# A change to a kernel

A Trainium2 kernel in raw Bass. Each change is traced through the code before it is run; then its result is given, and at the end why.

## The inputs

From the reference program:

~~~python
kernel_name = 'mk_vit_tower_postln_d1_tok_img768_r4_ded6db'
~~~

The reference program's inputs, by name, type and shape:

~~~text
x: float32 [64, 3, 224, 224]
L0_tok_Wp: float32 [192, 768]
L0_tok_bp: float32 [192]
L0_attn_bias: float32 []
L0_attn_Wq: float32 [192, 192]
L0_attn_bq: float32 [192]
L0_attn_Wk: float32 [192, 192]
L0_attn_bk: float32 [192]
L0_attn_Wv: float32 [192, 192]
L0_attn_bv: float32 [192]
L0_attn_Wo: float32 [192, 192]
L0_attn_bo: float32 [192]
L0_ffn_slots: float32 [64, 192]
L0_ffn_scale: float32 [64]
L0_ffn_fc1_weight: float32 [64, 192, 768]
L0_ffn_fc1_bias: float32 [64, 768]
L0_ffn_fc2_weight: float32 [64, 768, 192]
L0_ffn_fc2_bias: float32 [64, 192]
L0_ffn_norm_weight: float32 [192]
~~~

## The kernel

This version passes the check below. Parts that the changes do not touch are left out, as marked.

~~~python
from contextlib import ExitStack
from collections import namedtuple
import concourse.bass as bass
from concourse import mybir
F32 = mybir.dt.float32
BF16 = mybir.dt.bfloat16
ALU = mybir.AluOpType
ACT = mybir.ActivationFunctionType
AX_X = mybir.AxisListType.X
NB, NTOK, D = 64, 196, 192
PATCH = 768
HEADS, HD = 12, 16
NS, F = 64, 768
TT = 2
TP = NTOK // TT
KT = 2
KP = D // KT
# ... lines 18 to 23 left out
PARTS = 3
Q_STACK, K_STACK = (0, 0, 0, 1, 1, 2), (0, 1, 2, 0, 1, 0)
STACK = len(Q_STACK) * HD
EPS = 1e-5
BANK = 512
SBUF_WORDS = 53200
NPAIR = NS // 2
At = namedtuple("At", "n half par")
def nxt(b):
    return At(b.n + 1, b.half + b.par % 2, (b.par + 1) % 2)
def prv(b):
    return At(b.n - 1, b.half - 1 + b.par % 2, (b.par + 1) % 2)
def at(n):
    return At(n, n // 2, n % 2)
def later(b, n):
# ... lines 39 to 46 stand in the diff
LOWEST = -3.4028234e38
Ringed = namedtuple("Ringed", "n half par turn ring")
def ringed(i, u):
    return Ringed(RING * i + u, 2 * i + u // 2, u % 2, i + u // RING, u % RING)
class Step:
    def __init__(self, i, u):
        self.i, self.u = i, u
    def has(self, lag):
        return not isinstance(self.i, int) or 0 <= RING * self.i + self.u - lag < NPAIR
    def back(self, lag):
        return ringed(self.i, self.u - lag)
def route(engine, step):
    for n in range(-1, 2 * RING):
        step(Step(n // RING, n % RING))
    with engine.Fori(2, NPAIR // RING - 1) as i:
        for u in range(RING):
            step(Step(i, u))
    for u in range(RING + 4):
        step(Step(NPAIR // RING - 1, u))
class Layout:
    def __init__(self, arena, start):
        self.arena, self.at = arena, start
    def take(self, parts, *dims):
# ... lines 70 to 72 left out
        ap = self.arena[0:parts, self.at:self.at + size]
# ... lines 74 to 80 left out
    def take_bf16(self, parts, *dims):
# ... lines 82 to 86 left out
        return self.take(parts, size // 2).bitcast(BF16).rearrange(
            f"p ({' '.join(names)}) -> p {' '.join(names)}", **kw)
def vit_tower(nc, x, wp, bp, attn_bias, wqk, bqk, wv, bv, wo, bo, slots, scale, w1, w2, b2,
              norm_w, norm_c, ident_d, out):
    qk_dram = nc.dram_tensor("qk_parts", (2, MT, PARTS, 128, NTOK), BF16, kind="Internal").ap()
    lc_dram = nc.dram_tensor("logit_coefficients", (NB, NTOK), F32, kind="Internal").ap()
    y2_dram = nc.dram_tensor("slot_outputs", (NPAIR, 2, NB, D), F32, kind="Internal").ap()
    with ExitStack() as ctx:
        def sem(name):
            return ctx.enter_context(nc.semaphore(name))
        arena = ctx.enter_context(nc.sbuf_tensor("arena", [128, SBUF_WORDS], F32))
        psum = ctx.enter_context(nc.psum_tensor("psum", [128, 8 * BANK], F32))
        def bank(i, n=1):
# ... lines 100 to 104 left out
        bp_c = keep.take(128, 2)
        nw_c = keep.take(KP, KT)
        bqk_c = keep.take(128, MT)
        slwT = keep.take(KP, KT, NS)
# ... lines 109 to 117 left out
        y_words, c_words, w_words = KT * NB * NS, NPAIR * NTOK, 2 * KT * F + 2 * FK * D
        big_at = SBUF_WORDS - (y_words + c_words + 2 * w_words)
        big = Layout(arena, big_at)
        comb = big.take(128, NPAIR, NTOK)
        yT = big.take(KP, KT, NB, NS)
        w_at = big.at
        w1_s, w2_s = [], []
        for _ in range(2):
            w1_s.append(big.take(KP + 1, 2, 2, KT, F // 2))
            w2_s.append(big.take(128, 2, FK, D))
        assert tab.at <= big_at
        p1 = Layout(arena, big_at)
        xs = [p1.take(128, PK, NTOK) for _ in range(2)]
        wp_s = p1.take(128, PK, D)
        wqk_s = p1.take(KP, KT, MT * 128)
        wv_s = p1.take(KP, KT, D)
        wo_s = p1.take(128, 2, D)
        hT = [p1.take(KP, KT, NTOK) for _ in range(2)]
        parts = [p1.take_bf16(128, n, PARTS, NTOK) for n in (2, 1)]
        rest = [p1.take(128, n, NTOK) for n in (2, 1)]
        stacks = [[p1.take_bf16(STACK, HEADS, NTOK) for _ in range(2)] for _ in range(2)]
        vz = [p1.take(TP, TT, PAIRS * 4, HD) for _ in range(2)]
        sig = p1.take(TP, PAIRS, 2, TT, NTOK)
        aT = p1.take(128, 2, NTOK)
# ... lines 142 to 152 left out
        hT2 = [p2.take(KP, 2, KT, NTOK) for _ in range(2)]
        lcb = [p2.take(128, NTOK) for _ in range(2)]
        zs = [p2.take(128, NTOK) for _ in range(2)]
        pt = [p2.take(128, NTOK) for _ in range(2)]
# ... lines 157 to 164 left out
        yst = [p3.take(KP + 1, KT, 2, NB) for _ in range(2)]
# ... lines 166 to 170 left out
        cst = [p4.take(128, NTOK) for _ in range(RING)]
# ... lines 172 to 175 left out
        sd4, rs4, nm4 = ([p4.take(TP, 4) for _ in range(RING)] for _ in range(3))
        assert p4.at <= w_at
        ps_sc = [bank(0, 2).rearrange("p (h n) -> p h n", h=2), bank(2, 2).rearrange("p (h n) -> p h n", h=2)]
        ps_av, ps_x, ps_y, ps_z = bank(4), bank(5), bank(6), bank(7)
        def tiles(b, p, n):
            return b[0:p, 0:2 * n].rearrange("p (t n) -> p t n", t=2)
        const_in = sem("const_in")
        x_in = [sem("x_in0"), sem("x_in1")]
        (tok_done, hT_ready, qk01_done, qk2_done, qk01_high, qk2_high, qk01_rest, qk2_rest, qk01_mid, qk2_mid, qk01_parts,
         qk2_parts, v_done, v_ready, tr_done,
         hb_ready, sc_done, sig_done, av_done, aT_ready, o_done, r_ready, st_ready, mv_ready, u_ready,
         ss_ready, kept) = (sem(n) for n in (
             "tok_done", "hT_ready", "qk01_done", "qk2_done", "qk01_high", "qk2_high", "qk01_rest", "qk2_rest", "qk01_mid",
# ... lines 189 to 195 stand in the diff
            "tables_dve", "tables_act", "slT_done", "slwT_ready"))
        lcT_done, lcT_ready, lc_out = sem("lcT_done"), sem("lcT_ready"), sem("lc_out")
        lc_in = [sem("lc_in0"), sem("lc_in1")]
        h1_ready = [sem("h1_ready0"), sem("h1_ready1")]
        (h1_kept, hT2_done, hT2_ready, lg_done, zs_ready, nmt_ready, zr_done, mx_ready, zm_ready,
         ez_ready, sm_ready, rc_ready, en_ready, pt_ready, rzt_ready, pn_ready, d_done, dr_ready, e_done,
         comb_ready, y_done, ys_ready, yT_done, yT_ready) = (sem(n) for n in (
             "h1_kept", "hT2_done", "hT2_ready", "lg_done", "zs_ready", "nmt_ready", "zr_done",
             "mx_ready", "zm_ready", "ez_ready", "sm_ready", "rc_ready", "en_ready", "pt_ready",
             "rzt_ready", "pn_ready", "d_done", "dr_ready", "e_done", "comb_ready", "y_done", "ys_ready",
             "yT_done", "yT_ready"))
        w1_in = [[sem(f"w1_in{q}_{half}") for half in range(2)] for q in range(2)]
        w2_in = [[sem(f"w2_in{q}_{half}") for half in range(2)] for q in range(2)]
        b2_in, y2_biased = sem("b2_in"), sem("y2_biased")
        (yst_ready, ones_set, fc1_half, fc1_done, hid_ready, hidT_done, hidT_ready, fc2_half, fc2_done,
         y2_ready) = (sem(n) for n in (
             "yst_ready", "ones_set", "fc1_half", "fc1_done", "hid_ready", "hidT_done", "hidT_ready",
             "fc2_half", "fc2_done", "y2_ready"))
        y2_out = [sem("y2_out0"), sem("y2_out1")]
        y2_in = [sem(f"y2_in{u}") for u in range(RING)]
        (cst_ready, cm_done, rf_ready, st4_ready, mv4_ready, sd4_ready, rs4_ready, nm4_ready, ob_ready) = (
            sem(n) for n in ("cst_ready", "cm_done", "rf_ready", "st4_ready", "mv4_ready", "sd4_ready",
                             "rs4_ready", "nm4_ready", "ob_ready"))
        out_done = [sem(f"out_done{u}") for u in range(RING)]
        consts = [
            (wp_s, wp), (bp_c, bp), (wqk_s, wqk), (bqk_c, bqk),
# ... lines 222 to 225 left out
        for tile, row in ((bv_b, bv), (bo_b, bo), (nw_b, norm_w)):
            for t in range(TT):
                consts.append((tile[:, t, :], row.rearrange("(a d) -> a d", a=1).to_broadcast([TP, D])))
        CONSTS = 16 * len(consts)
# ... lines 230 to 232 left out
        def _(sp):
# ... lines 234 to 237 left out
            def restack(b, fresh=False):
                for w, made in ((0, qk01_parts), (1, qk2_parts)):
                    if w == 0 and not fresh:
                        sp.wait_ge(stack_in[b.par], 16 * 2 * len(Q_STACK) * b.half)
                    sp.wait_ge(made, b.n + 1)
                    sp.dma_start(qk_dram[b.par, (0, 2)[w]:(2, MT)[w]].rearrange("m c p n -> p (m c) n"),
                                 parts[w].rearrange("p m c n -> p (m c) n")).then_inc(parts_out[w], 16)
                if not fresh:
# ... lines 246 to 248 left out
                for w, order in ((0, Q_STACK), (1, K_STACK)):
                    src = qk_dram[b.par].rearrange("m c (w f h) n -> c w f m (h n)", w=2, f=HD)
                    for i, part in enumerate(order):
                        sp.dma_start(stacks[w][b.par][HD * i:HD * (i + 1)].rearrange("p (m h) n -> p m (h n)", m=MT),
                                     src[part, w]).then_inc(stack_in[b.par], 16)
            for n in range(2):
                sp.dma_start(xs[n], x[n]).then_inc(x_in[n], 16)
                for tile, src in (consts[0:4] if n == 0 else consts[4:]):
                    sp.dma_start(tile, src).then_inc(const_in, 16)
            def step(b, more=True, fresh=False):
                if more:
                    load_x(nxt(nxt(b)))
                restack(b, fresh)
            step(at(0), fresh=True)
            step(at(1), fresh=True)
            with sp.Fori(1, NB // 2 - 1) as i:
                step(At(2 * i, i, 0))
                step(At(2 * i + 1, i, 1))
            step(at(NB - 2), more=False)
            step(at(NB - 1), more=False)
            def load_w1(j):
                for half, used in enumerate((fc1_half, fc1_done)):
                    if later(j, 2):
                        sp.wait_ge(used, j.n - 1)
                    sp.dma_start(w1_s[j.par][:, half].rearrange("p s k f -> p s (k f)"),
                                 w1[bass.ds(2 * j.n, 2), half].rearrange("s p k f -> p s (k f)")
                                 ).then_inc(w1_in[j.par][half], 16)
            def load_w2(j):
                for half, used in enumerate((fc2_half, fc2_done)):
                    if later(j, 2):
                        sp.wait_ge(used, j.n - 1)
                    ks = slice(half * (FK // 2), (half + 1) * (FK // 2))
                    sp.dma_start(w2_s[j.par][:, :, ks, :].rearrange("p s k d -> p s (k d)"),
                                 w2[bass.ds(2 * j.n, 2), :, ks, :].rearrange("s p k d -> p s (k d)")
                                 ).then_inc(w2_in[j.par][half], 16)
# ... lines 284 to 287 left out
            def load_lc(p):
                if later(p, 2):
                    sp.wait_ge(zs_ready, p.n - 1)
                for u in range(2):
                    sp.dma_start(lcb[p.par][NS * u:NS * u + NS, :],
                                 lc_dram[bass.ds(2 * p.n + u, 1), :].to_broadcast([NS, NTOK])
# ... lines 294 to 301 left out
            with sp.Fori(1, NPAIR // 2) as i:
                load_lc(At(2 * i, i, 0))
                load_lc(At(2 * i + 1, i, 1))
# ... lines 305 to 311 left out
            def step(j, w1_too=True):
                ahead = nxt(nxt(j))
                if w1_too:
                    load_w1(nxt(ahead))
                load_w2(ahead)
                store_y2(j)
            with sp.Fori(0, NPAIR // 2 - 2) as i:
                step(At(2 * i, i, 0))
                step(At(2 * i + 1, i, 1))
            step(at(NPAIR - 4))
            step(at(NPAIR - 3), w1_too=False)
# ... lines 323 to 328 left out
            def load_y2(i):
                if later(i, RING):
# ... lines 331 to 337 left out
            with sp.Fori(1, NPAIR // RING) as i:
                for u in range(RING):
                    load_y2(ringed(i, u))
            for s in out_done:
                sp.wait_ge(s, 16 * (NPAIR // RING))
        @block.tensor
        def _(pe):
            mm, tr = nc.tensor.matmul, nc.tensor.transpose
            def tok(b, part):
                if part == 0:
                    if b.par == 0:
                        for landed in x_in:
                            pe.wait_ge(landed, 16 * (b.half + 1))
                    if later(b, 2):
# ... lines 352 to 357 stand in the diff
                            mm(ps_x[64 * u:64 * u + 64, NTOK:2 * NTOK], wp_s[:, k, 128:D], xs[u][:, k, :],
                               start=k == 0, stop=k == PK - 1)
                ks = range(PK) if b.par == 0 else range(part * (PK // 2), (part + 1) * (PK // 2))
                if b.par == 1 or part == 1:
                    for k in ks:
                        last = mm(ps_x[:, 0:NTOK], wp_s[:, k, 0:128], xs[b.par][:, k, :],
                                  start=k == 0, stop=k == PK - 1)
                if part == 1:
                    last.then_inc(tok_done, 1)
            def qk_tiles(b, tiles_in, bankap, done):
                for i, m in enumerate(tiles_in):
                    for k in range(KT):
                        last = mm(bankap[:, i * NTOK:(i + 1) * NTOK], wqk_s[:, k, m * 128:(m + 1) * 128],
                                  hT[b.par][:, k, :], start=k == 0, stop=k == KT - 1)
                last.then_inc(done, 1)
            def qk01(b):
                pe.wait_ge(hT_ready, b.n + 1)
                if later(b, 3):
                    pe.wait_ge(r_ready, b.n - 2)
                elif b.n == 1:
                    pe.wait_ge(qk01_rest, 1)
                qk_tiles(b, (0, 1), ps_y, qk01_done)
            def qk2(b):
                if later(b, 2):
                    pe.wait_ge(hb_ready, b.n)
                elif b.n == 1:
                    pe.wait_ge(qk2_rest, 1)
                qk_tiles(b, (2,), ps_z, qk2_done)
            def by_token(lhs, w, bankap, done):
                o = tiles(bankap, TP, D)
                for t in range(TT):
                    for k in range(KT):
                        last = mm(o[:, t, :], lhs[:, k, t * TP:(t + 1) * TP], w[:, k, :],
                                  start=k == 0, stop=k == KT - 1)
# ... lines 392 to 397 stand in the diff
            def h_transposed1(b):
                pe.wait_ge(qk2_rest, max(b.n + 1, 2) if isinstance(b.n, int) else b.n + 1)
                if not later(b, 2) and b.n == 1:
                    pe.wait_ge(hb_ready, 1)
                o = tiles(ps_z, TP, D)
                for t in range(TT):
                    for k in range(KT):
                        last = tr(o[:, t, k * KP:(k + 1) * KP], hT[b.par][:, k, t * TP:(t + 1) * TP],
                                  ident[0:KP, 0:KP])
                last.then_inc(tr_done, 1)
            def scores(b, g, first=False):
                if g == 0:
                    pe.wait_ge(stack_in[b.par], 16 * 2 * len(Q_STACK) * (b.half + 1))
                if not (first and g < 2):
                    pe.wait_ge(sig_done, 6 * b.n + g - 1)
                q_st, k_st = stacks[0][b.par], stacks[1][b.par]
                for a in range(2):
                    h = 2 * g + a
                    for t in range(TT):
                        last = mm(ps_sc[g % 2][0:TP, a, t * NTOK:(t + 1) * NTOK],
                                  k_st[:, h, t * TP:(t + 1) * TP], q_st[:, h, :],
                                  start=True, stop=True)
                last.then_inc(sc_done, 1)
            def attend(b, half, first=False):
                pe.wait_ge(sig_done, 6 * b.n + (4, 6)[half])
                if half == 0:
                    pe.wait_ge(v_ready, b.n + 1)
                    if not first:
                        pe.wait_ge(aT_ready, b.n)
                def strip(c, g, a, t, start, stop):
                    vt = vz[b.par][:, t, 4 * g + 2 * a:4 * g + 2 * a + 2, :]
                    return mm(ps_av[32 * c:32 * c + 32, half * NTOK:(half + 1) * NTOK],
                              vt.rearrange("p a f -> p (a f)"), sig[:, g, a, t, :], start=start, stop=stop)
                if half == 0:
                    for a in range(2):
                        for t in range(TT):
                            for c in range(STRIPS):
                                last = strip(c, c, a, t, a == 0 and t == 0, a == 1 and t == TT - 1)
                else:
                    for t in range(TT):
                        for c in range(STRIPS):
                            last = strip(c, STRIPS + c // 2, c % 2, t, t == 0, t == TT - 1)
                last.then_inc(av_done, 1)
            def o_proj(b):
                pe.wait_ge(aT_ready, b.n + 1)
                pe.wait_ge(qk01_rest, min(b.n + 3, NB) if isinstance(b.n, int) else b.n + 3)
                by_token(aT, wo_s, ps_y, o_done)
            def step(b, first=False, project_next=True, value_next=True):
                ahead = nxt(nxt(b))
                scores(b, 0, first)
                if not first:
                    attend(prv(b), 1)
                if value_next:
                    values(nxt(b))
                scores(b, 1, first)
                if value_next:
                    h_transposed1(nxt(b))
                if project_next:
                    tok(ahead, 0)
                scores(b, 2)
                if project_next:
                    tok(ahead, 1)
                scores(b, 3)
                if not first:
# ... lines 462 to 471 stand in the diff
                for part in range(2):
                    tok(at(n), part)
                qk01(at(n))
                qk2(at(n))
            values(at(0))
            h_transposed1(at(0))
            step(at(0), first=True)
            with pe.Fori(0, NB // 2 - 2) as i:
                step(At(2 * i + 1, i, 1))
                step(At(2 * i + 2, i + 1, 0))
            step(at(NB - 3))
            step(at(NB - 2), project_next=False)
            step(at(NB - 1), project_next=False, value_next=False)
            attend(at(NB - 1), 1)
            o_proj(at(NB - 1))
            pe.wait_ge(r_ready, NB)
# ... lines 488 to 491 left out
            for k in range(KT):
                last = tr(ps_y[0:KP, k * NS:(k + 1) * NS], slot_sq[:, k * KP:(k + 1) * KP], ident[0:NS, 0:NS])
            last.then_inc(slT_done, 1)
            pe.wait_ge(slwT_ready, 1)
            def h_transposed(p):
                for s in h1_ready:
                    pe.wait_ge(s, p.n + 1)
                if later(p, 1):
                    pe.wait_ge(hT2_ready, p.n)
                for u in range(2):
                    o = tiles(bank(u), KP, NTOK)
                    for k in range(KT):
                        for t in range(TT):
                            last = tr(o[:, k, t * TP:(t + 1) * TP], h1s[p.ring][:, u, t, k * KP:(k + 1) * KP],
                                      ident[0:TP, 0:TP])
                last.then_inc(hT2_done, 1)
            def logits(p):
                pe.wait_ge(hT2_ready, p.n + 1)
                if later(p, 1):
                    pe.wait_ge(zs_ready, p.n)
                for k in range(KT):
                    for u in range(2):
                        last = mm(bank(2)[NS * u:NS * u + NS, 0:NTOK], slwT[:, k, :], hT2[p.par][:, u, k, :],
                                  start=k == 0, stop=k == KT - 1)
                last.then_inc(lg_done, 1)
            def logit_rows(p):
                pe.wait_ge(zs_ready, p.n + 1)
                if later(p, 1):
# ... lines 520 to 523 left out
            def weights_transposed(p):
                pe.wait_ge(pn_ready, p.n + 1)
                if later(p, 1):
# ... lines 527 to 531 left out
                if later(p, 1):
# ... lines 533 to 536 left out
            def slot_inputs(p):
                pe.wait_ge(dr_ready, p.n + 1)
                if later(p, 1):
# ... lines 540 to 545 left out
            def y_transposed(p):
                pe.wait_ge(ys_ready, p.n + 1)
                if later(p, 1):
                    pe.wait_ge(yT_ready, p.n)
                for k in range(KT):
                    last = tr(bank(7)[0:KP, 2 * NS * k:2 * NS * (k + 1)], ys[p.par][:, k * KP:(k + 1) * KP], ident)
# ... lines 552 to 561 left out
            def fc1(j, fresh=False):
                pe.wait_ge(yst_ready, j.n + 1)
                if not fresh:
                    pe.wait_ge(hid_ready, j.n - 1)
                for half in range(2):
                    pe.wait_ge(w1_in[j.par][half], 16 * (j.half + 1))
                    for k in range(KT):
                        K = KP + 1 if k == KT - 1 else KP
                        for s in range(2):
                            last = mm(bank(2 * j.par + half)[64 * s:64 * s + 64, 0:F // 2],
                                      yst[j.par][0:K, k, s, :],
                                      w1_s[j.par][0:K, half, s, k, :],
                                      start=k == 0, stop=k == KT - 1)
                    last.then_inc((fc1_half, fc1_done)[half], 1)
            def hidden_transposed(j):
                pe.wait_ge(hid_ready, j.n + 1)
                if later(j, 1):
# ... lines 579 to 582 left out
            def fc2(j):
                pe.wait_ge(hidT_ready, j.n + 1)
                if later(j, 1):
                    pe.wait_ge(y2_ready, j.n)
                for half in range(2):
                    pe.wait_ge(w2_in[j.par][half], 16 * (j.half + 1))
                    for k in range(half * (FK // 2), (half + 1) * (FK // 2)):
# ... lines 590 to 592 left out
                    last.then_inc((fc2_half, fc2_done)[half], 1)
            def expert(j, last=False, fresh=False):
                hidden_transposed(j)
                if not last:
                    fc1(nxt(j), fresh)
                fc2(j)
            fc1(at(0), fresh=True)
            expert(at(0), fresh=True)
            with pe.Fori(0, NPAIR // 2 - 1) as i:
                expert(At(2 * i + 1, i, 1))
                expert(At(2 * i + 2, i + 1, 0))
            expert(at(NPAIR - 1), last=True)
            def combine(i):
                pe.wait_ge(y2_biased, i.n + 1)
                pe.wait_ge(cst_ready, i.n + 1)
                if later(i, RING):
# ... lines 609 to 619 left out
            with pe.Fori(1, NPAIR // RING) as i:
                for u in range(RING):
                    combine(ringed(i, u))
        @block.scalar
        def _(act):
            fn = nc.scalar.activation
            def sigmoid(b, g, first=False):
                act.wait_ge(sc_done, 6 * b.n + g + 1)
                if not first:
                    act.wait_ge(av_done, 2 * b.n + g // STRIPS - 1)
                fn(sig[:, g].rearrange("p a t n -> p a (t n)"), ps_sc[g % 2][0:TP, :, 0:TT * NTOK],
                   ACT.Sigmoid, bias=abias, scale=float(D) ** -0.5).then_inc(sig_done, 1)
            def h_out(b):
# ... lines 633 to 645 stand in the diff
                    act.wait_ge(parts_out[w], 16 * b.n)
                for i in range((2, 1)[w]):
                    m = 2 * w + i
# ... lines 649 to 679 stand in the diff
            fn(slot_s[:, 1:2], slot_s[:, 0:1], ACT.Sqrt).then_inc(tables_act, 1)
            act.wait_ge(tables_dve, 7)
            fn(lcoef, tmp, ACT.Sqrt).then_inc(tables_act, 1)
            fn(ssu, ssu, ACT.Sqrt).then_inc(tables_act, 1)
            def normalise(p):
                if later(p, 4):
                    act.wait_ge(y_done, p.n - 3)
                    act.wait_ge(h1_kept, p.n - 3)
                for t in range(TT):
                    row = bass.ds(4 * p.n + t, 1)
                    last = fn(h1s[p.ring][:, 0, t, :], res[:, row, :].rearrange("p a d -> p (a d)"),
                              ACT.Identity, bias=nmr[:, row], scale=rstd[:, row])
                last.then_inc(h1_ready[0], 1)
            def hT2_out(p):
                act.wait_ge(hT2_done, p.n + 1)
                if later(p, 2):
                    act.wait_ge(lg_done, p.n - 1)
                fn(hT2[p.par].rearrange("p u k n -> p u (k n)"),
                   bank(0, 2).rearrange("p (u n) -> p u n", u=2)[0:KP, :, 0:KT * NTOK],
                   ACT.Identity).then_inc(hT2_ready, 1)
            def exp_slots(p):
                act.wait_ge(zm_ready, p.n + 1)
                fn(ez[p.par], ez[p.par], ACT.Exp).then_inc(ez_ready, 1)
            def exp_tokens(p):
                act.wait_ge(nmt_ready, p.n + 1)
                if later(p, 2):
                    act.wait_ge(d_done, p.n - 1)
                fn(pt[p.par], zs[p.par], ACT.Exp, bias=nmt[p.par], accum_out=zt[p.par]).then_inc(pt_ready, 1)
            def comb_out(p):
                act.wait_ge(e_done, p.n + 1)
                fn(comb[:, bass.ds(p.n, 1), :].rearrange("p a n -> p (a n)"),
                   bank(5)[:, 0:NTOK], ACT.Copy).then_inc(comb_ready, 1)
            def y_out(p):
                act.wait_ge(y_done, p.n + 1)
                if later(p, 2):
                    act.wait_ge(yT_done, p.n - 1)
                fn(ys[p.par], bank(6)[:, 0:D], ACT.Copy).then_inc(ys_ready, 1)
            def yT_out(p):
                act.wait_ge(yT_done, p.n + 1)
                for k in range(KT):
                    last = fn(yT[:, k, bass.ds(2 * p.n, 2), :].rearrange("p u s -> p (u s)"),
                              bank(7)[0:KP, 2 * NS * k:2 * NS * (k + 1)], ACT.Copy, scale=nw_c[:, k:k + 1])
# ... lines 722 to 729 left out
            def gelu(j):
                act.wait_ge(fc1_done, j.n + 1)
                if later(j, 1):
                    act.wait_ge(hidT_done, j.n)
                fn(hid.rearrange("p (h f) -> p h f", h=2),
# ... lines 735 to 737 left out
            with act.Fori(0, NPAIR // 2 - 1) as i:
                gelu(At(2 * i + 1, i, 1))
                gelu(At(2 * i + 2, i + 1, 0))
            gelu(at(NPAIR - 1))
            def root(i):
                act.wait_ge(mv4_ready, i.n + 1)
                fn(sd4[i.ring], mv4[i.ring][:, :, 1], ACT.Sqrt, bias=eps_c).then_inc(sd4_ready, 1)
            def final(i):
                act.wait_ge(nm4_ready, i.n + 1)
                if later(i, RING):
                    act.wait_ge(out_done[i.ring], 16 * i.turn)
                for t in range(4):
                    last = fn(ob[i.ring][:, t, :], rf[i.ring][:, t, :], ACT.Identity,
                              bias=nm4[i.ring][:, t:t + 1], scale=rs4[i.ring][:, t:t + 1])
# ... lines 752 to 758 left out
            with act.Fori(1, NPAIR // RING - 1) as i:
# ... lines 760 to 764 left out
                final(ringed(NPAIR // RING - 1, u - 1))
            final(ringed(NPAIR // RING - 1, RING - 1))
        @block.gpsimd
        def _(pool):
            copy = nc.gpsimd.tensor_copy
            nc.gpsimd.memset(eps_c, EPS)
            for v in vz:
                last = nc.gpsimd.memset(v, 0.0)
            last.then_inc(vz_zero, 1)
            def keep_rows(b):
                pool.wait_ge(r_ready, b.n + 1)
                copy(res[:, bass.ds(2 * b.n, 2), :], rt[b.par]).then_inc(kept, 1)
                pool.wait_ge(mv_ready, b.n + 1)
# ... lines 778 to 802 stand in the diff
                        pool.wait_ge(s, RING * i + u + 1)
                    copy(res[:, bass.ds(2 * TT * (RING * i + u), 2 * TT), :],
                         h1s[u].rearrange("p u t d -> p (u t) d")).then_inc(h1_kept, 1)
            pool.wait_ge(yT_ready, NPAIR)
            pool.wait_ge(comb_ready, NPAIR)
            pool.wait_ge(h1_kept, NPAIR)
            for n, y in enumerate(yst):
                nc.gpsimd.memset(y[KP:KP + 1], 1.0).then_inc(ones_set, 1)
                pool.wait_ge(ones_set, n + 1)
            def stage_y(j, fresh=False):
                if not fresh:
                    pool.wait_ge(fc1_done, j.n - 1)
                for k in range(KT):
                    last = copy(yst[j.par][0:KP, k], yT[:, k, :, bass.ds(2 * j.n, 2)].rearrange("p b s -> p s b"))
# ... lines 817 to 819 left out
            with pool.Fori(1, NPAIR // 2) as i:
                stage_y(At(2 * i, i, 0))
                stage_y(At(2 * i + 1, i, 1))
            def stage_c(i):
                if later(i, RING):
                    pool.wait_ge(cm_done, i.n - RING + 1)
                copy(cst[i.ring], comb[:, bass.ds(i.n, 1), :].rearrange("p a n -> p (a n)")).then_inc(cst_ready, 1)
# ... lines 827 to 833 left out
            with pool.Fori(1, NPAIR // RING) as i:
                for u in range(RING):
                    stage_c(ringed(i, u))
        @block.vector
        def _(dve):
            v = nc.vector
            def rests(b, w):
                done, ready = (qk01_high, qk2_high)[w], (qk01_rest, qk2_rest)[w]
                dve.wait_ge(done, b.n + 1)
                if later(b, 1):
                    dve.wait_ge((qk01_parts, qk2_parts)[w], b.n)
                for i in range((2, 1)[w]):
                    m = 2 * w + i
                    last = v.scalar_tensor_tensor(out=rest[w][:, i, :],
                                                  in0=(ps_y, ps_z)[w][:, i * NTOK:(i + 1) * NTOK],
# ... lines 849 to 854 stand in the diff
                                ).then_inc((qk01_parts, qk2_parts)[w], 1)
            def v_out(b):
                dve.wait_ge(v_done, b.n + 1)
                if later(b, 2):
                    dve.wait_ge(av_done, 2 * b.n - 2)
                dst = vz[b.par].rearrange("p t (g a) f -> p (t g) a f", a=4)[:, :, 0:4:3, :]
                v.tensor_tensor(dst, ps_x[0:TP, 0:TT * D].rearrange("p (g a f) -> p g a f", a=2, f=HD),
                                bv_b.rearrange("p t (g a f) -> p (t g) a f", a=2, f=HD),
# ... lines 863 to 880 stand in the diff
                last.then_inc(st_ready, 1)
                apart(dve, vz_zero, 1)
                dve.wait_ge(st_ready, b.n + 1)
                for t in range(TT):
                    last = v.bn_aggr(mvt[b.par][:, t, :], st[:, t, :])
                last.then_inc(mv_ready, 1)
                dve.wait_ge(mv_ready, b.n + 1)
                for t in range(TT):
                    last = v.scalar_tensor_tensor(out=ut[:, t, :], in0=rt[b.par][:, t, :],
                                                  scalar=mvt[b.par][:, t, 0:1], in1=nw_b[:, t, :],
                                                  op0=ALU.subtract, op1=ALU.mult)
                last.then_inc(u_ready, 1)
                dve.wait_ge(u_ready, b.n + 1)
                for t in range(TT):
                    last = v.tensor_tensor_reduce(out=ut[:, t, :], in0=ut[:, t, :], in1=ut[:, t, :], scale=1.0,
                                                  scalar=0.0, op0=ALU.mult, op1=ALU.add,
# ... lines 897 to 926 stand in the diff
            with dve.Fori(1, NB // 2 - 2) as i:
                step(At(2 * i + 1, i, 1))
                step(At(2 * i + 2, i + 1, 0))
# ... lines 930 to 936 stand in the diff
                made[0] += 1
                ins.then_inc(tables_dve, 1)
                dve.wait_ge(tables_dve, made[0])
            def rooted(n):
                dve.wait_ge(tables_act, n)
            dve.wait_ge(kept, 3 * NB)
            table(v.tensor_scalar(tmp, mv[:, :, 1], EPS, None, ALU.add))
            table(v.tensor_tensor_reduce(out=slot_sq, in0=slot_rows, in1=slot_rows, scale=1.0, scalar=0.0,
                                         op0=ALU.mult, op1=ALU.add, accum_out=slot_s[:, 0:1]))
            rooted(1)
            table(v.reciprocal(rstd, lcoef))
            table(v.scalar_tensor_tensor(out=nmr, in0=mv[:, :, 0], scalar=-1.0, in1=rstd, op0=ALU.mult,
                                         op1=ALU.mult))
# ... lines 950 to 968 left out
            for k in range(KT):
                last = v.tensor_scalar(slwT[:, k, :], ps_y[0:KP, k * NS:(k + 1) * NS], nw_c[:, k:k + 1], None,
                                       ALU.mult)
            last.then_inc(slwT_ready, 1)
            def normalise(p):
                if later(p, 4):
# ... lines 975 to 981 left out
            def logits_waits(p):
                dve.wait_ge(lg_done, p.n + 1)
                dve.wait_ge(lc_in[p.par], 32 * p.half + 32)
                if later(p, 2):
                    dve.wait_ge(zr_done, p.n - 1)
                    dve.wait_ge(pt_ready, p.n - 1)
            def logits_out(p):
                v.tensor_tensor_reduce(out=zs[p.par], in0=bank(2)[:, 0:NTOK], in1=lcb[p.par], scale=1.0,
# ... lines 990 to 993 left out
            def slot_max(p):
# ... lines 995 to 998 left out
                if later(p, 2):
# ... lines 1000 to 1018 left out
            def dispatch_rows(p):
                dve.wait_ge(d_done, p.n + 1)
                if later(p, 2):
# ... lines 1022 to 1033 left out
            def hidden_out(j):
                dve.wait_ge(hidT_done, j.n + 1)
                if later(j, 1):
# ... lines 1037 to 1039 left out
            def y2_rows(j, fresh=False):
                dve.wait_ge(fc2_done, j.n + 1)
                if not fresh:
                    dve.wait_ge(y2_out[j.par], 16 * j.half)
                v.tensor_copy(y2o[j.par], bank(6)[:, 0:D]).then_inc(y2_ready, 1)
            def expert(j, fresh=False):
                hidden_out(j)
                y2_rows(j, fresh)
            expert(at(0), True)
            expert(at(1), True)
            with dve.Fori(1, NPAIR // 2) as i:
                expert(At(2 * i, i, 0))
                expert(At(2 * i + 1, i, 1))
            def pair(i, first=False, last=False):
                if not last:
                    dve.wait_ge(cm_done, i.n + 1)
                    if later(i, RING):
# ... lines 1057 to 1061 left out
                if not first:
# ... lines 1063 to 1070 left out
                if not first:
# ... lines 1072 to 1074 left out
                if not last:
                    apart(dve, vz_zero, 1)
# ... lines 1077 to 1081 left out
            for u in range(RING):
                pair(ringed(0, u), first=u == 0)
            with dve.Fori(1, NPAIR // RING) as i:
# ... lines 1085 to 1087 left out
def kernel(**inputs):
# ... lines 1089 to 1093 left out
    def rows(w, tiles):
        return w.reshape(tiles, w.shape[0] // tiles, -1).transpose(1, 0, 2)
    def by_head(w):
        return w.reshape(-1, MT, 1, HPT, HD).transpose(0, 1, 2, 4, 3)
    w1 = a["L0_ffn_fc1_weight"].reshape(NS, KT, KP, 2, F // 2)
    b1 = np.zeros((NS, 2, 1, KT, F // 2), w1.dtype)
    b1[:, :, 0, KT - 1] = a["L0_ffn_fc1_bias"].reshape(NS, 2, F // 2)
    turned = np.r_[0:KP, D - (128 - KP):D, KP:D - (128 - KP)]
# ... lines 1102 to 1105 left out
    arrays = {
        "x": x.reshape(NB, PK, 128, NTOK).transpose(0, 2, 1, 3),
# ... lines 1108 to 1124 left out
        "norm_c": a["L0_ffn_norm_weight"].reshape(KT, KP).T,
# ... lines 1126 to 1129 left out
    for name, arr in arrays.items():
        arr = np.ascontiguousarray(arr)
        feeds[f"in_{name}"] = arr
        aps.append(nc.dram_tensor(f"in_{name}", arr.shape, mybir.dt.from_np(arr.dtype), kind="ExternalInput").ap())
    out = nc.dram_tensor("out", (NB, NTOK, D), F32, kind="ExternalOutput").ap()
# ... lines 1135 to 1137 left out
~~~

## The check

Each version is built for the chip and then run in the instruction-level simulator with its race detector on. The run must end, and the outputs must be finite and agree with the reference within bounds. A version can fail by a data race, a semaphore race, a deadlock, NaN or inf, wrong values, a read of memory that it has not written, or a refusal by the build. The simulator fills memory that was never written with NaN and refuses most reads of bytes that still belong to an earlier tile.

## Change 1, to the kernel above

~~~diff
--- before.py
+++ after.py
@@ -39,8 +39,6 @@
     return not isinstance(b.n, int) or b.n >= n
 def apart(engine, done, value):
     engine.wait_ge(done, value)
-def count(engine, value):
-    return value if isinstance(value, int) else engine.to_reg(value)
 SLOTS_AT = 16
 LCOEF_AT = 13
 RING = 4
@@ -189,7 +187,7 @@
              "qk2_mid", "qk01_parts", "qk2_parts", "v_done",
              "v_ready", "tr_done", "hb_ready", "sc_done", "sig_done", "av_done", "aT_ready", "o_done",
              "r_ready", "st_ready", "mv_ready", "u_ready", "ss_ready", "kept"))
-        vz_zero = sem("vz_zero")
+        vz_zero, next_ready = sem("vz_zero"), sem("next_ready")
         parts_out = [sem("qk01_parts_out"), sem("qk2_parts_out")]
         stack_in = [sem("stack_in0"), sem("stack_in1")]
         tables_dve, tables_act, slT_done, slwT_ready = (sem(n) for n in (
@@ -352,6 +350,7 @@
                         pe.wait_ge(v_ready, b.n)
                     elif b.n == 1:
                         pe.wait_ge(hT_ready, 1)
+                        pe.wait_ge(next_ready, 1)
                 if b.par == 0 and part == 0:
                     for k in range(PK):
                         for u in range(2):
@@ -392,6 +391,8 @@
                 last.then_inc(done, 1)
             def values(b):
                 pe.wait_ge(hT_ready, max(b.n + 1, 2) if isinstance(b.n, int) else b.n + 1)
+                if b.par == 0:
+                    pe.wait_ge(next_ready, b.half + 1)
                 if not later(b, 2) and b.n == 1:
                     pe.wait_ge(v_ready, 1)
                 by_token(hT[b.par], wv_s, ps_x, v_done)
@@ -462,10 +463,9 @@
                     o_proj(prv(b))
                 scores(b, 4)
                 attend(b, 0, first)
+                scores(b, 5)
                 if project_next:
                     qk01(ahead)
-                scores(b, 5)
-                if project_next:
                     qk2(ahead)
             pe.wait_ge(const_in, CONSTS)
             for n in range(2):
@@ -633,13 +633,21 @@
                 act.wait_ge(tok_done, b.n + 1)
                 if later(b, 2):
                     act.wait_ge(tr_done, b.n)
-                moves = [(b.par, slice(0, KP), 0, slice(0, KP), 0), (b.par, slice(64, KP), 1, slice(KP, 128), 0)]
+                moves = [(slice(0, KP), 0, slice(0, KP), 0), (slice(64, KP), 1, slice(KP, 128), 0)]
                 if b.par == 0:
-                    moves += [(u, slice(0, 64), 1, slice(64 * u, 64 * u + 64), 1) for u in range(2)]
-                for image, dst, tile, src, part in moves:
-                    last = fn(hT[image][dst, tile, :], ps_x[src, part * NTOK:(part + 1) * NTOK], ACT.Identity,
+                    moves.append((slice(0, 64), 1, slice(0, 64), 1))
+                for dst, tile, src, part in moves:
+                    last = fn(hT[b.par][dst, tile, :], ps_x[src, part * NTOK:(part + 1) * NTOK], ACT.Identity,
                               bias=bp_c[src, part:part + 1])
                 last.then_inc(hT_ready, 1)
+            def attention_out(b, fresh=False):
+                act.wait_ge(av_done, 2 * b.n + 2)
+                if not fresh:
+                    act.wait_ge(o_done, b.n)
+                fn(aT, tiles(ps_av, 128, NTOK), ACT.Copy).then_inc(aT_ready, 1)
+            def next_h_out(b):
+                fn(hT[1][0:64, 1, :], ps_x[64:128, NTOK:2 * NTOK], ACT.Identity,
+                   bias=bp_c[64:128, 1:2]).then_inc(next_ready, 1)
             def high_part(b, w):
                 act.wait_ge((qk01_done, qk2_done)[w], b.n + 1)
                 if later(b, 1):
@@ -649,31 +657,40 @@
                     last = fn(parts[w][:, i, 0, :], (ps_y, ps_z)[w][:, i * NTOK:(i + 1) * NTOK],
                               ACT.Identity, bias=bqk_c[:, m:m + 1])
                 last.then_inc((qk01_high, qk2_high)[w], 1)
-            def step(b, first=False, project_next=True):
+            def step(b, first=False, early=False, project_next=True):
                 ahead = nxt(nxt(b))
-                for g in range(3):
-                    sigmoid(b, g, first)
+                sigmoid(b, 0, first)
+                if not first:
+                    attention_out(prv(b), fresh=early)
+                sigmoid(b, 1, first)
+                sigmoid(b, 2, first)
                 if project_next:
                     h_out(ahead)
                 sigmoid(b, 3, first)
+                if project_next and ahead.par == 0:
+                    next_h_out(ahead)
                 sigmoid(b, 4, first)
+                sigmoid(b, 5, first)
                 if project_next:
                     high_part(ahead, 0)
-                sigmoid(b, 5, first)
-                if project_next:
                     high_part(ahead, 1)
             act.wait_ge(const_in, CONSTS)
             for n in range(2):
                 h_out(at(n))
+                if n == 0:
+                    next_h_out(at(n))
                 high_part(at(n), 0)
                 high_part(at(n), 1)
             step(at(0), first=True)
-            with act.Fori(0, NB // 2 - 2) as i:
+            step(at(1), early=True)
+            step(at(2))
+            with act.Fori(1, NB // 2 - 2) as i:
                 step(At(2 * i + 1, i, 1))
                 step(At(2 * i + 2, i + 1, 0))
             step(at(NB - 3))
             step(at(NB - 2), project_next=False)
             step(at(NB - 1), project_next=False)
+            attention_out(at(NB - 1))
             act.wait_ge(tables_dve, 1)
             fn(lcoef, tmp, ACT.Sqrt).then_inc(tables_act, 1)
             act.wait_ge(tables_dve, 2)
@@ -778,25 +795,9 @@
                 copy(mv[:, bass.ds(2 * b.n, 2), :], mvt[b.par]).then_inc(kept, 1)
                 pool.wait_ge(ss_ready, b.n + 1)
                 copy(ssu[:, bass.ds(2 * b.n, 2)], sst[b.par]).then_inc(kept, 1)
-            def middle_part(b):
-                made_n = count(pool, b.n + 1)
-                for w, (rests, mid) in enumerate(((qk01_rest, qk01_mid), (qk2_rest, qk2_mid))):
-                    apart(pool, const_in, CONSTS)
-                    pool.wait_ge(rests, made_n)
-                    copy(parts[w][:, :, 1, :], rest[w]).then_inc(mid, 1)
-            for n in range(2):
-                middle_part(at(n))
-            middle_part(at(2))
-            with pool.Fori(1, NB // 2 - 1) as i:
-                for b in (At(2 * i, i, 0), At(2 * i + 1, i, 1)):
-                    keep_rows(prv(prv(b)))
-                    middle_part(nxt(b))
-            for b in (at(NB - 2), at(NB - 1)):
-                keep_rows(prv(prv(b)))
-                if b.n < NB - 1:
-                    middle_part(nxt(b))
-            keep_rows(at(NB - 2))
-            keep_rows(at(NB - 1))
+            with pool.Fori(0, NB // 2) as i:
+                keep_rows(At(2 * i, i, 0))
+                keep_rows(At(2 * i + 1, i, 1))
             with pool.Fori(0, NPAIR // RING) as i:
                 for u in range(RING):
                     for s in h1_ready:
@@ -849,6 +850,9 @@
                                                   scalar=bqk_c[:, m:m + 1], in1=parts[w][:, i, 0, :],
                                                   op0=ALU.add, op1=ALU.subtract)
                 last.then_inc(ready, 1)
+            def middle_part(b, w):
+                dve.wait_ge((qk01_rest, qk2_rest)[w], b.n + 1)
+                v.tensor_copy(parts[w][:, :, 1, :], rest[w]).then_inc((qk01_mid, qk2_mid)[w], 1)
             def low_part(b, w):
                 dve.wait_ge((qk01_mid, qk2_mid)[w], b.n + 1)
                 v.tensor_tensor(parts[w][:, :, 2, :], rest[w], parts[w][:, :, 1, :], ALU.subtract
@@ -863,18 +867,16 @@
                                 ALU.add).then_inc(v_ready, 1)
             def h_rows(b):
                 dve.wait_ge(tr_done, b.n + 1)
+                if later(b, 2):
+                    dve.wait_ge(r_ready, b.n - 1)
                 v.tensor_tensor(hb[b.par], tiles(ps_z, TP, D), bo_b, ALU.add).then_inc(hb_ready, 1)
-            def attention_out(b, first=False):
-                dve.wait_ge(av_done, 2 * b.n + 2)
-                if not first:
-                    dve.wait_ge(o_done, b.n)
-                v.tensor_copy(aT, tiles(ps_av, 128, NTOK)).then_inc(aT_ready, 1)
-            def finish(b, early=False):
+            def residual(b, early=False):
                 dve.wait_ge(o_done, b.n + 1)
                 dve.wait_ge(hb_ready, b.n + 1)
                 if not early:
                     dve.wait_ge(kept, 3 * b.n - 3)
                 v.tensor_tensor(rt[b.par], tiles(ps_y, TP, D), hb[b.par], ALU.add).then_inc(r_ready, 1)
+            def finish(b):
                 dve.wait_ge(r_ready, b.n + 1)
                 for t in range(TT):
                     last = v.bn_stats(st[:, t, :], rt[b.par][:, t, :])
@@ -897,30 +899,31 @@
                                                   accum_out=sst[b.par][:, t:t + 1])
                 last.then_inc(ss_ready, 1)
                 dve.wait_ge(ss_ready, b.n + 1)
+            def make_parts(b, values=True):
+                rests(b, 0)
+                middle_part(b, 0)
+                rests(b, 1)
+                low_part(b, 0)
+                middle_part(b, 1)
+                if values:
+                    v_out(b)
+                low_part(b, 1)
             def step(b, first=False, early=False, project_next=True, value_next=True):
                 if not first:
-                    attention_out(prv(b), first=early and b.n == 1)
-                if value_next:
-                    v_out(nxt(b))
-                if not first:
-                    finish(prv(b), early=early)
+                    residual(prv(b), early=early)
                 if value_next:
                     h_rows(nxt(b))
+                if not first:
+                    finish(prv(b))
                 if project_next:
-                    ahead = nxt(nxt(b))
-                    for w in range(2):
-                        rests(ahead, w)
-                    for w in range(2):
-                        low_part(ahead, w)
+                    make_parts(nxt(nxt(b)))
             dve.wait_ge(const_in, CONSTS)
             dve.wait_ge(vz_zero, 1)
             for n in range(2):
-                rests(at(n), 0)
-                rests(at(n), 1)
-                low_part(at(n), 0)
-                low_part(at(n), 1)
+                make_parts(at(n), values=False)
             v_out(at(0))
             h_rows(at(0))
+            v_out(at(1))
             step(at(0), first=True)
             step(at(1), early=True)
             step(at(2), early=True)
@@ -930,7 +933,7 @@
             step(at(NB - 3))
             step(at(NB - 2), project_next=False)
             step(at(NB - 1), project_next=False, value_next=False)
-            attention_out(at(NB - 1))
+            residual(at(NB - 1))
             finish(at(NB - 1))
             made = [0]
             def table(ins):
~~~

### Trace

1. Hunks in order.
- `count` goes; semaphore `next_ready` is added.
- PE: `tok` at n=1 and `values` at even n gain `next_ready` waits; `scores(b, 5)` moves ahead of `qk01(ahead)`.
- ACT: `h_out` loses the write of `hT[1][0:64, 1]` from `ps_x[64:128]`, which becomes `next_h_out`. `attention_out` (`ps_av`, `aT`, `av_done`, `o_done`, `aT_ready`) arrives from DVE. Both `high_part` calls follow sigmoid 5, and step(1), step(2) are peeled.
- Pool: `middle_part` goes, leaving a plain `keep_rows` loop.
- DVE: `middle_part` arrives, `h_rows` gains an `r_ready` wait, `finish` splits into `residual` and `finish`, and `v_out` moves into `make_parts`, one image earlier. Prologue and tail follow suit.

2. Who writes `hT[1][0:64, 1]` before image 1 reads it? ACT does `h_out(0)`, then `next_h_out(0)`, giving next_ready=1. PE's `tok(at(1), 0)` waits `next_ready >= 1` before `qk01(1)`. Later, `qk01(3)` sits in PE step(1), after `values(2)`, which waits `next_ready >= 2`. In the loop, `values(At(2i+2, i+1, 0))` waits i+2, exactly the number of calls for 0, 2, ..., 2i+2. The last even image is 62 (half 31, wait 32); ACT step(60) supplies call 32. All odd readers come after that wait on PE.

3. Can the delayed write hit older readers of `hT[1]`? `next_h_out(n)` follows `h_out(n)` on ACT, which waits `tr_done >= n`. That is `h_transposed1(n-1)`, the last PE reader of image n-1, and PE matmuls complete in program order. For n=2 the wait is tr_done 2, `h_transposed1(1)`. The WAR is covered.

4. Can PE overwrite `ps_x` (bank 5) while `next_h_out` reads it? After `tok(ahead, 1)` the next `ps_x` writer is `values(ahead)` in the following step, held by `next_ready`. In the prologue it is `tok(1)`, held explicitly. DVE's `v_out(ahead)` waits `v_done` of that same `values`, so it cannot share the bank with ACT either.

5. `attention_out` on ACT. For b=1: `attention_out(0, fresh=True)` waits av_done 2, from `attend(0, 1)`, issued after `scores(1, 0)`. For b=2: av_done 4, o_done 1, from `o_proj(0)` in PE step(1). Middle b=30: av_done 60, o_done 29. Tail: av_done 128, o_done 63 from PE step(63). `attend(b, 0)` waits `aT_ready >= b` before rewriting bank 4, and `o_proj` waits b+1 before reading `aT`. ACT may read PSUM and write fp32 SBUF, so the operands are legal. Does this block ACT in a cycle? `attend(prv, 1)` needs sigmoids up to 6b, all already issued on ACT, so no.

6. The moved `v_out(ahead)` is the main deadlock question. In DVE step(b), `v_out(b+2)` waits v_done b+3, so DVE stalls until PE step(b+1) reaches `values(b+2)`. PE must first finish step(b): `o_proj(b-1)` needs `qk01_rest >= b+2`, from DVE step(b-1); `qk01(b+2)` needs r_ready b, from `residual(b-1)` at the head of DVE step(b); `qk2(b+2)` needs hb_ready b+2, from `h_rows(b+1)`, also earlier in that step. Then `scores(b+1, 0)` needs the stacks of b+1, whose `low_part(b+1, 1)` ended DVE step(b-1). `attend(b, 1)` needs sigmoid(b,5), which waits only on scores and old `av_done`. Hence `values(b+2)` is reachable.

7. First trip: the prologue's `v_out(1)` waits `values(1)` in PE step(0), behind `scores(0, 0)`. Those stacks come from `make_parts(at(0), values=False)`. `values(1)` waits v_ready 1, from `v_out(0)`. Then `h_transposed1(1)` needs hb_ready 1 from `h_rows(0)`, issued before `v_out(1)`. `tok(2)` needs v_ready 2, from `v_out(1)`. Step(0) proceeds.

8. Last trips: step(61) makes parts and `v_out(63)`; PE step(62) runs `values(63)`. Steps 62 and 63 make none. v_ready totals 64, with neither a missing nor a repeated call.

9. Does the early `v_out` overwrite a `vz` still in use? `v_out(b+2)` waits av_done 2b+2, meaning both halves of image b. PE runs `attend(b, 1)` just before `values(b+2)`. Bank 5 is next overwritten by `tok`, which waits `v_ready >= b.n`. Closed.

10. `hb` slots: `h_rows(b+1)` shares its slot with `residual(b-1)`. The added wait is r_ready b, and residual is now issued first. At b=1, `h_rows(2)` waits 1, from `residual(0)`. RAW is held by hb_ready in `residual`.

11. `middle_part` on DVE writes bf16 `parts[..., 1, :]` after waiting qk_rest b+1. Are the old DMA reads finished? `high_part` waits `parts_out` 16n, then raises high, which `rests` awaits; the chain reaches DVE. `rest` is rewritten only after the previous `low_part` count. `low_part` waits its mid count, covering same-engine RAW. The copy has equal shapes [128,n,196] and still converts fp32 to bf16.

12. `qk01(2)` has no wait of its own beyond `hT_ready`: was `ps_y` released by `rests(1, 0)`? PE's `h_transposed1(0)` waits qk2_rest 2, raised by `rests(1, 1)`, after DVE has waited for qk01_rest 2 inside `middle_part(1, 0)`. Ordered. Later, `o_proj(b-1)` waits qk01_rest b+2 and `qk01(b+2)` waits r_ready b.

13. Can `high_part(b+2, 1)` hang on `parts_out` 16(b+2)? That DMA needs `low_part(b+1, 1)`, behind `v_out(b+1)`, behind `values(b+1)` early in PE step(b). PE reaches it without that ACT instruction. The waits at lines 234 to 248 are partly left out; the printed ones close no cycle.

14. Scores reorder: `scores(b, 5)` waits sig_done 6b+4, sigmoid(b,3), and ACT reaches it after `h_out(ahead)`, whose `tok` precedes scores 3. `next_h_out` waits on nothing new.

15. Pool: 32 trips of two `keep_rows` give 192 = `3 * NB`. `residual(b)` waits 3b-3, i.e. rows b-2 copied, protecting `rt`, `mvt` and `sst`; step(3) is the first non-early one, wait 3 for `residual(2)`. `eps_c` still precedes `vz_zero`, which DVE awaits.

16. Phase change: ACT's later writes follow `tables_dve`, raised after `kept` 192, after `residual(63)` waited o_done 64, so reads of `aT` and `wo_s` are over. PE waits `r_ready` NB before reusing banks. `count` has no printed remaining user; omitted lines cannot be judged.

17. Weighing: no fault was found. The riskiest new access is the late ACT read of `ps_x[64:128]` with its write into `hT[1]`; `pe.wait_ge(next_ready, b.half + 1)` closes it for bank and readers, and `act.wait_ge(tr_done, b.n)` for the old contents. The early `v_out` is next, and its cycle does not form. The forecast is a pass, with residual doubt in the omitted SP waits.

Verdict before the run: it passes the check (chance of passing: 89 in 100).

### Result

The version failed with a data race.

~~~text
PsumBankConflict: PSUM bank conflict (core 0): PE WRITE(psum) and the earlier DVE READ(psum) both use PSUM bank 6, partitions 0-31, and nothing orders them: the earlier instruction is DVE instruction #1247 and engine PE is only synchronized with DVE instructions through #1246.
Prior Instruction I-3719 : DVE TensorTensor wait:S[kept]>=180 out=[dt.float32@arena_set+48918:[[53200, 98], [1, 384]]] in=[dt.float32@psum_set+3072:[[4096, 98], [1, 384]], dt.float32@arena_set+46998:[[53200, 98], [1, 384]]] op=AluOpType.add  update:S[r_ready]++1
Current Instruction I-1103 :  PE Matmult wait:S[qk01_rest]>=64 out=[dt.float32@psum_set+3072:[[4096, 98], [1, 192]]] in=[dt.float32@arena_set+32640:[[53200, 128], [1, 192]], dt.float32@arena_set+46222:[[53200, 128], [1, 98]]] start_tensor_calc=True stop_tensor_calc=False tile_size=(128, 128) tile_position=(0, 0) 
~~~

## Trying a fix

The DVE read waits `kept` >= 180 = 3 * 61 - 3, so it is `residual(61)`, reading `ps_y` (bank 6). The PE write waits `qk01_rest` >= 64 and follows it, so it is `o_proj(62)`. `o_proj(b)` waits `min(b.n + 3, NB)`. Up to b=61 count b+3 comes from DVE step(b), after `residual(b-1)`. At b=62 the clamp leaves 64, raised in DVE step(61), before `residual(61)` in step(62). Moving `attention_out` to ACT set the fault off: `aT_ready` 63 used to come from DVE after `finish(61)`; now it orders nothing on DVE. `o_proj(63)` has the same gap against `residual(62)`. A repair must make PE wait for r_ready b before `o_proj(b)`. Waiting in `o_proj` covers both and keeps `attention_out` on ACT; only the integer calls, images 60 to 63, need it.

~~~diff
--- before.py
+++ after.py
@@ -443,4 +443,6 @@
                 pe.wait_ge(aT_ready, b.n + 1)
                 pe.wait_ge(qk01_rest, min(b.n + 3, NB) if isinstance(b.n, int) else b.n + 3)
+                if isinstance(b.n, int):
+                    pe.wait_ge(r_ready, b.n)
                 by_token(aT, wo_s, ps_y, o_done)
             def step(b, first=False, project_next=True, value_next=True):
~~~

Waits r_ready 62 and 63 put `o_proj(62)` and `o_proj(63)` after `residual(61)` and `residual(62)`. No cycle forms: DVE reaches `residual(61)` after `v_out(63)`, fed by `values(63)` in PE step(62), and `residual(62)` after `h_rows(63)`, fed in that step too. The next increment needs the waiting `o_proj`, so the count cannot run ahead. The doubt left is a fault in the phase change or in omitted lines that this one hid; a pass is likely. Chance of passing: 87 in 100.

The patched version passed the check.

The run confirms that the two added tail waits order the `ps_y` accesses, and nothing else failed; the patched version was not run on a chip. The patch cures the fault and keeps `attention_out` on ACT. "images 60 to 63, need it" is false: only `o_proj(62)` and `o_proj(63)` do. For 60 and 61 the `qk01_rest` wait already follows the residual, so `r_ready` adds no order there. "A repair must make PE wait" is too strict: any chain of waits from the completion of `residual(b-1)` to `o_proj(b)` would order them, such as an `r_ready` wait on ACT ahead of the increment of `aT_ready` in the tail. "now it orders nothing on DVE" is too broad: through the waits of ACT, `aT_ready` 63 still follows older DVE work, but it does not follow `residual(61)`. No needed overlap is given up.

## Why change 1 failed

Two engines may access the same PSUM bank and quadrant only when the accesses are ordered, in this kernel by a wait, or a chain of waits and queue order; the checker's message applies this rule. Before the change, the DVE queue protected these lines: `aT_ready` was raised behind the older `ps_y` read, so one wait for `aT` also released bank 6.

On a chip the Trainium skill's page "PSUM — Partial Sum Buffer" makes overlapping access to one bank and quadrant a `PSUM_COLLISION` with mostly wrong reads; a write landing before the read would also replace image 61's sums. Whether timing makes them meet is not run.

The trace in hindsight. Step 12 is where it went wrong. It closed bank 6 with "`o_proj(b-1)` waits qk01_rest b+2 and `qk01(b+2)` waits r_ready b", a steady-state formula. It was not worked out for `o_proj(62)` and `o_proj(63)`, where `min(b.n + 3, NB)` saturates and `project_next=False` removes `qk01`.

Step 5 ran the tail of `attention_out` for `av_done` and `o_done`, and checked bank 4 and `aT`. It did not ask what else `aT_ready` had carried when DVE raised it. Step 6 used the same unclamped `qk01_rest >= b+2`, harmless there for the deadlock question.

Step 16 placed the `r_ready` wait for NB before later bank reuse, but that wait follows `o_proj(at(NB - 1))`, too late for either tail projection. The patched version puts the wait inside `o_proj`. Listing the waits of each peeled call, with the DVE step that satisfies each, would have shown the gap.

To carry over. When a semaphore's producer moves to another engine, list the older reads and writes that its queue position used to cover, and recheck each consumer in the loop and in the peeled steps, above all the last ones, where clamped waits and skipped calls may stop ordering them.
